# A change to a kernel

A Trainium2 kernel in raw Bass. Each change is traced through the code before it is run; then its result is given, and at the end why.

## The inputs

From the reference program:

~~~python
kernel_name = 'mk_seq_postln_d2_jaxref_r8_c25c16'
~~~

The reference program's inputs, by name, type and shape:

~~~text
L0_attn_x: float32 [8, 256, 128]
L0_attn_Wqkv: float32 [128, 384]
L0_attn_bqkv: float32 [384]
L0_attn_Wproj: float32 [128, 128]
L0_attn_bproj: float32 [128]
L0_ffn_W_exp: float32 [128, 512]
L0_ffn_b_exp: float32 [512]
L0_ffn_up_weights: float32 [9, 256, 2, 2]
L0_ffn_up_bias: float32 [512]
L0_ffn_down_weights: float32 [9, 256, 2, 2]
L0_ffn_W_con: float32 [512, 128]
L0_ffn_b_con: float32 [128]
L0_ffn_down_bias: float32 [128]
L1_attn_Wqa: float32 [128, 64]
L1_attn_Wqb: float32 [64, 128]
L1_attn_Wkva: float32 [128, 32]
L1_attn_Wkvb: float32 [32, 64]
L1_attn_Wout: float32 [128, 128]
L1_attn_bout: float32 [128]
L1_ffn_w_gate: int32 [384, 128]
L1_ffn_w_up: int32 [384, 128]
L1_ffn_w_down: int32 [128, 384]
~~~

## The kernel

This version passes the check below. Parts that the changes do not touch are left out, as marked.

~~~python
import numpy as np
import concourse.bass as bass
from concourse import mybir
from contextlib import ExitStack
NB = 8
T = 256
W = 128
P = 128
H = 16
D = W // H
TOK = NB * T
NT = TOK // P
QT = T // P
HU = 512
HC = HU // P
LOW = 7
HS = 384
SC = HS // P
DEQUANT = float(np.float32(1.0 / 127.0))
QLORA, KVLORA, KVH = 64, 32, 4
FT = 512
NF = TOK // FT
FS = FT // P
EPS = 1e-5
SCALE = float(D) ** -0.5
MASKED = -1e30
BATCHES = 2 * NB
HEADS = BATCHES * H
QUADS = HEADS // 4
STRIPS, GROUPS, STRIP = 4, 4, 32
ROWS, MAXROW = D, STRIP - 1
QK_RING, V_RING, E_RING, S_RING = 4, 3, 4, 3
VCOL, VPAD, BLOCK = 32, 264, 32
FAC = 2 ** (LOW + 1) - 2
LEAD = 14
AT_QK, AT_QKIN, AT_ROPE = (-34, -40, -44), -28, -34
AT_MT, AT_V, AT_PV = (-6, 2), ((-8, -2), (0, 0)), (12, 20)
AT_NORM, AT_ATT, AT_PROJ, AT_LN, AT_XT = 22, 24, 26, 28, 32
AT_UP1, AT_DN1, AT_LN1 = (34, 38, 44), 46, 56
AT_UP0, AT_GELU, AT_DN0, AT_LN0, AT_XT0 = (50, 54, 64, 66), 66, (70, 72), 74, 80
BXU, BXD, TURN, JOIN, BV, XB_AT, WF_AT, LATE = (4, 6), 16, 32, 22, 0, 14, 38, -2
FIRST, FINAL = AT_QK[2], HEADS + 44
STEPS = range(FIRST, FINAL, 2)
FIRST_AT, EARLY, FILL = (FIRST, -12, -8, -4), (None, -10, 2), 8
def batch_at(g, offset, layers=(0, 1)):
    b, rest = divmod(g - offset, H)
    return b if rest == 0 and 0 <= b < BATCHES and b // NB in layers else None
def by_layer(g, offsets):
    found = [batch_at(g, offsets[l], (l,)) for l in range(2)]
    return found[0] if found[0] is not None else found[1]
def projected_at(g):
    if g in EARLY:
        return EARLY.index(g)
    b = batch_at(g, AT_QK[2])
    if b is not None and len(EARLY) <= b < BATCHES - 1 and b % 2 == 1:
        return b
    b = by_layer(g, AT_QK)
    return b if b is not None and b >= len(EARLY) and (b % 2 == 0 or b == BATCHES - 1) else None
def values_at(g):
    for l in range(2):
        for parity in range(2):
            b = batch_at(g, AT_V[l][parity], (l,))
            if b is not None and b % 2 == parity:
                return b
    return None
def loads_of(b):
    return b // QK_RING + (1 if b % QK_RING else 0)
def half_at(g, offsets):
    for t in range(2):
        if (b := batch_at(g, offsets[t])) is not None:
            return 2 * b + t
    return None
def tile_at(g, offset):
    n, rest = divmod(g - offset, 2 * H)
    return n if rest == 0 and 0 <= n < NF else None
def block_kernel(nc, x_nat, x_t, ones, wfirst, bfirst, wqk0, wv0, bqk0, bv0, wproj, bproj, u0, d0, fac_u, fac_d, bfw, bup, bcon, bdown,
                 wqa_t, wqb, wkva_t, wkvb, wout, bout, rope_c, rope_s, wi_all, ident, causal, out):
    F32, I32 = mybir.dt.float32, mybir.dt.int32
    ALU = mybir.AluOpType
    ACT = mybir.ActivationFunctionType
    AX = mybir.AxisListType
    ctx = ExitStack()
    with ctx:
        def sb(name, shape, dt=F32):
            return ctx.enter_context(nc.sbuf_tensor(name, shape, dt))
        def sem(name):
            return ctx.enter_context(nc.semaphore(name))
        wfirst_sb = sb("wfirst_sb", [P, GROUPS, 2, W])
        bfirst_sb = sb("bfirst_sb", [P, GROUPS, 2])
# ... lines 90 to 123 left out
        mask_sb = sb("mask_sb", [P, T])
        half = sb("half", [P, FS])
        warm = sb("warm", [P, 1])
        xt = sb("xt", [P, TOK])
        xb = sb("xb", [P, NT, W])
        qk = sb("qk", [P, 2, 2, T])
        ry = sb("ry", [P, 2, T])
        rs = sb("rs", [P, 2, T])
        QK = sb("QK", [P, QK_RING, GROUPS, 2, T])
        V = sb("V", [P, V_RING, 4, VPAD])
        mx = sb("mx", [P, 2, QT, 8])
        mt = sb("mt", [8, 2, T])
        masked_s = sb("masked_s", [P, 2, T + P])
        E = sb("E", [P, E_RING, 4, 2 * T])
# ... lines 138 to 141 left out
        NA, N0, N1 = [{"r": sb(f"r_{k}", [P, n, W]), "stats": sb(f"stats_{k}", [P, n, 6]), "mv": sb(f"mv_{k}", [P, n, 2]),
                       "ve": sb(f"ve_{k}", [P, n]), "nm": sb(f"nm_{k}", [P, n]), "rstd": sb(f"rstd_{k}", [P, n]),
                       "ln": sb(f"ln_{k}", [P, 2, n, W])}
                      for k, n in (("a", QT), ("f", FS), ("g", QT))]
# ... lines 146 to 149 left out
        SM = [ctx.enter_context(nc.psum_tensor(f"SM{i}", [P, 512], F32)) for i in range(S_RING)]
        ST = [ctx.enter_context(nc.psum_tensor(f"ST{i}", [P, 512], F32)) for i in range(S_RING)]
        G = [ctx.enter_context(nc.psum_tensor(f"G{i}", [P, 512], F32)) for i in range(2)]
        ld = {n: sem(f"ld_{n}") for n in ("x0", "x", "first", "groups", "qk", "v", "id", "bf", "up", "bv", "bvc", "xb", "proj", "l1", "next", "rope", "gate")}
        zeros_ready, v_clean, half_ready = sem("zeros_ready"), sem("v_clean"), sem("half_ready")
        bv_ready, bproj_ready, xb0_ready, bnext_ready = sem("bv_ready"), sem("bproj_ready"), sem("xb0_ready"), sem("bnext_ready")
        last_ready = sem("last_ready")
        bv_ps, filled = sem("bv_ps"), sem("filled")
        idle_ready, first_ps, first_out = sem("idle_ready"), sem("first_ps"), sem("first_out")
        path_ready = [sem(f"path_ready{i}") for i in range(2)]
        mid_ready = sem("mid_ready")
        bx_ps, bx_out, bd_ps, bd_out = sem("bx_ps"), sem("bx_out"), sem("bd_ps"), sem("bd_out")
# ... lines 162 to 164 left out
        A = {n: sem(f"a_{n}") for n in (
# ... lines 166 to 170 left out
        F1 = {n: sem(f"f1_{n}") for n in (
            "up_ps", "th_ready", "hid_ready", "down_ps", "res_done", "var_ready", "ln_ready")}
        qk_in = [sem(f"qk_in{i}") for i in range(QK_RING)]
# ... lines 174 to 177 left out
        g_bank = {}
        block = ctx.enter_context(nc.Block())
        def over_partitions(vec):
            return vec.rearrange("(a n) -> a n", a=1).broadcast_to([P, W])
        def layer(b):
            return b // NB
        def place(m):
            b, h = divmod(m, H)
            return b, h // STRIPS, h % STRIPS
        @block.sync
        def _(sp):
            sp.dma_start(xt[:, 0:T], x_t[:, 0:T]).then_inc(ld["x0"], 16)
            sp.dma_start(wqk_sb[:, :, :], wqk0).then_inc(ld["qk"], 16)
            sp.dma_start(bqk_sb[:, :], bqk0).then_inc(ld["qk"], 16)
            sp.dma_start(xt[:, T:TOK], x_t[:, T:TOK]).then_inc(ld["x"], 16)
            sp.dma_start(id32[:, :], ident).then_inc(ld["id"], 16)
            sp.dma_start(wv_sb[:, :], wv0).then_inc(ld["v"], 16)
# ... lines 195 to 200 left out
            for b in range(1, QK_RING):
                sp.wait_ge(zeros_ready, b)
                sp.dma_start(QK[MAXROW:P:STRIP, b, :, 1, :], ones).then_inc(ones_in[b], 16)
            late = [(ld["xb"], xb[:, :, :], x_nat)]
            late += [(ld["next"], dst[:, :], over_partitions(src))
# ... lines 206 to 211 left out
            for g in STEPS:
                if (n := half_at(g - 2, AT_MT)) is not None:
                    b, t = divmod(n, 2)
                    sp.wait_ge(A["mt_ready"], n + 1)
                    sp.dma_start(QK[MAXROW:P:STRIP, b % QK_RING, 2 * t:2 * t + 2, 0, :], mt[:, n % 2, :]).then_inc(m_in[n % 4], 16)
                b = projected_at(g - 2)
                if b is None or layer(b) == 1:
                    b = batch_at(g, AT_QKIN, (1,))
                if b is not None and b != 1:
                    if layer(b) == 0:
                        sp.wait_ge(A["qk_out"], 2 * b)
                    else:
                        sp.wait_ge(A["rotated"], b - NB + 1)
                    if b < QK_RING:
                        sp.wait_ge(zeros_ready, b)
                    else:
                        sp.wait_ge(A["st_ps"], H * (b - QK_RING + 1))
                    for j in range(STRIPS):
                        sp.dma_start(QK[STRIP * j:STRIP * j + ROWS, b % QK_RING, :, :, :], qk[j:P:STRIPS, b % 2, :, :])\
                            .then_inc(qk_in[b % QK_RING], 16)
                if (b := projected_at(g - 2)) is not None and layer(b) == 1:
                    sp.wait_ge(A["y_out"], b - NB + 1)
                    if b > NB:
                        sp.wait_ge(A["rotated"], b - NB)
                    for lo in (0, P // 2):
                        hi = P // 2 - lo
                        sp.dma_start(rs[lo:lo + P // 2, :, :], ry[hi:hi + P // 2, :, :]).then_inc(swapped[b % 2], 16)
                if 0 <= (i := (g - LATE) // 2) < len(late):
                    loaded, dst, src = late[i]
# ... lines 241 to 248 left out
        def _(pe):
            claims = []
            last_reader = {}
            def claim(task, semaphore, value, g=0):
                banks = G + SM + ST if g >= HEADS else G
                i = len(claims) % len(banks)
                if i in last_reader:
                    pe.wait_ge(*last_reader[i])
                elif i >= len(G) + S_RING:
                    pe.wait_ge(A["exp_done"], HEADS)
                elif i >= len(G):
                    pe.wait_ge(A["max_done"], HEADS)
                claims.append(task)
                last_reader[i] = (semaphore, value)
                g_bank[task] = banks[i]
                return banks[i]
            def max_scores(m, c):
                b, r, j = place(m)
                if c == 1:
                    if b == 0 and j == 0:
                        pe.wait_ge(first_out, 2 * (r + 1))
                    elif m % H == 0:
                        pe.wait_ge(qk_in[b % QK_RING], 16 * STRIPS * loads_of(b))
                    if m >= S_RING:
                        pe.wait_ge(A["max_done"], m - S_RING + 1)
                rows = slice(STRIP * j, STRIP * j + MAXROW)
                q = QK[rows, b % QK_RING, r, 0, c * P:(c + 1) * P]
                if layer(b) == 0:
                    cols, keys = slice(c * T, (c + 1) * T), slice(0, T)
                else:
                    cols, keys = (slice(T, T + P), slice(0, P)) if c == 0 else (slice(0, T), slice(0, T))
                ins = nc.tensor.matmul(SM[m % S_RING][:, cols], q, QK[rows, b % QK_RING, r, 1, keys], start=True, stop=True)
                if c == 0:
                    ins.then_inc(A["sm_ps"], 1)
            def exp_scores(m, c):
                b, r, j = place(m)
                if c == 0:
                    if m % 8 == 0:
                        n = m // 8
                        pe.wait_ge(m_in[n % 4], 16 * (n // 4 + 1))
                    if m % H == 0 and 0 < b < QK_RING:
                        pe.wait_ge(ones_in[b], 16)
                    if m >= S_RING:
                        pe.wait_ge(A["exp_done"], m - S_RING + 1)
                    else:
                        pe.wait_ge(filled, m + FILL - S_RING + 1)
                rows = slice(STRIP * j, STRIP * (j + 1))
                q0 = c * P if layer(b) == 1 else 0
                ins = nc.tensor.matmul(ST[m % S_RING][:, c * T:(c + 1) * T - q0], QK[rows, b % QK_RING, r, 1, c * P:(c + 1) * P],
                                       QK[rows, b % QK_RING, r, 0, q0:T], start=True, stop=True)
                if c == 1:
                    ins.then_inc(A["st_ps"], 1)
            def filler(m, c):
                j = m % STRIPS
                rows = slice(STRIP * j, STRIP * j + MAXROW)
                if c == 0 and m >= S_RING - FILL:
                    pe.wait_ge(filled, m + FILL - S_RING + 1)
                ins = nc.tensor.matmul(ST[m % S_RING][:, c * T:(c + 1) * T], QK[rows, 0, 0, 1, c * P:(c + 1) * P],
                                       QK[rows, 0, 0, 0, :], start=True, stop=True)
                if c == 1:
                    ins.then_inc(filled, 1)
            def scores(g):
                for long in range(2):
                    for m in (g + LEAD, g + LEAD + 1):
                        if 0 <= m < HEADS:
                            max_scores(m, 1 - long)
                    for m in (g, g + 1):
                        if 0 <= m < HEADS:
                            exp_scores(m, long)
                        elif -FILL <= m < 0:
                            filler(m, long)
            pe.wait_ge(idle_ready, 1)
            for i in range(S_RING):
                nc.tensor.matmul(ST[i][:, :], idle[:, 0:P], idle[:, :], start=True, stop=True)
            for g in STEPS:
                scores(g)
                for r in range(GROUPS):
                    if g == FIRST_AT[r]:
                        bank = claim(("first", r), first_out, 2 * (r + 1))
                        if r == 0:
                            pe.wait_ge(ld["x0"], 16)
                            pe.wait_ge(ld["first"], 32)
                        elif r == 1:
                            pe.wait_ge(ld["groups"], 16)
                        for s in range(2):
                            ins = nc.tensor.matmul(bank[:, s * T:(s + 1) * T], wfirst_sb[:, r, s, :], xt[:, 0:T], start=True, stop=True)
                        ins.then_inc(first_ps, 1)
                if (n := half_at(g, AT_MT)) is not None:
                    bank = claim(("mt", n), A["mt_ready"], n + 1)
                    if n == 0:
                        pe.wait_ge(ld["id"], 16)
                    pe.wait_ge(A["max_done"], 8 * (n + 1))
                    for q in range(QT):
                        ins = nc.tensor.transpose(bank[0:8, q * P:(q + 1) * P], mx[:, n % 2, q, :], id32[:, :])
                    ins.then_inc(A["mt_ps"], 1)
                for c in range(HC):
                    if (n := tile_at(g, AT_UP0[c])) is not None:
# ... lines 346 to 350 left out
                        nc.tensor.matmul(bank[:, :], wup[:, c * P:(c + 1) * P], xt[:, n * FT:(n + 1) * FT],
                                         start=True, stop=True).then_inc(F0["up_ps"], 1)
                for c in range(SC):
                    if (b := batch_at(g, AT_UP1[c], (1,))) is not None:
                        i = b - NB
                        bank = claim(("up1", i, c), F1["hid_ready"], SC * i + c + 1, g)
                        if c == 0:
# ... lines 358 to 360 left out
                        for s in range(2):
                            ins = nc.tensor.matmul(bank[:, s * T:(s + 1) * T], wf[:, s, c * P:(c + 1) * P],
                                                   xt[:, i * T:(i + 1) * T], start=True, stop=True)
                        ins.then_inc(F1["up_ps"], 1)
                for half_tile in range(2):
                    if (n := tile_at(g, AT_DN0[half_tile])) is not None:
                        bank = claim(("dn0", n, half_tile), F0["res_done"], 2 * n + half_tile + 1)
                        if half_tile == 0:
                            pe.wait_ge(F0["hid_ready"], n + 1)
                            if n == 0:
                                pe.wait_ge(bd_out, 1)
# ... lines 372 to 377 left out
                if (b := batch_at(g, AT_DN1, (1,))) is not None:
                    i = b - NB
                    bank = claim(("dn1", i), F1["res_done"], i + 1, g)
                    pe.wait_ge(F1["hid_ready"], SC * (i + 1))
                    for q in range(QT):
                        for c in range(SC):
                            ins = nc.tensor.matmul(bank[:, q * W:(q + 1) * W], hid1[:, i % 2, c, q * P:(q + 1) * P],
                                                   wf[:, 2, c * W:(c + 1) * W], start=(c == 0), stop=(c == SC - 1))
                    ins.then_inc(F1["down_ps"], 1)
                if (b := batch_at(g, AT_PROJ)) is not None:
                    bank = claim(("proj", b), A["res_done"], b + 1, g)
# ... lines 389 to 397 left out
                if (b := batch_at(g, AT_XT)) is not None:
                    bank = claim(("xt", b), A["xt_ready"], b + 1, g)
                    pe.wait_ge(A["ln_ready"], b + 1)
                    for q in range(QT):
                        ins = nc.tensor.transpose(bank[:, q * P:(q + 1) * P], NA["ln"][:, b % 2, q, :], id32[:, :])
                    ins.then_inc(A["xt_ps"], 1)
                if (n := tile_at(g, AT_XT0)) is not None:
                    bank = claim(("xt0", n), F0["xt_ready"], n + 1)
# ... lines 406 to 435 left out
                if (n := half_at(g, AT_PV)) is not None:
                    b, t = divmod(n, 2)
                    bank = claim(("pv", n), A["turned"], n + 1, g)
                    if layer(b) == 0:
                        pe.wait_ge(A["exp_done"], 8 * (n + 1))
                    else:
                        pe.wait_ge(A["masked"], 4 * (n - 2 * NB + 1))
                    if t == 0:
                        pe.wait_ge(A["v_ready"], b + 1)
                    for e in range(2):
                        for k in range(QT):
                            q0 = k * P if layer(b) == 1 else 0
                            for j in range(STRIPS):
                                col = VPAD * 2 * k + 256 * e + VCOL * (STRIPS * t + j)
# ... lines 450 to 454 left out
                if g == BV:
                    bank = claim("bv", bproj_ready, 1)
                    pe.wait_ge(bv_ready, 1)
                    pe.wait_ge(ld["bv"], 32)
                    nc.tensor.matmul(bank[:, 0:W], bv_all[:, :], wproj_sb[:, :], start=True, stop=True).then_inc(bv_ps, 1)
                if g == JOIN:
                    bank = claim("join", wl1_ready, 1)
                    pe.wait_ge(ld["l1"], 64)
                    nc.tensor.matmul(bank[:, 0:W], wqa_sb[:, :], wqb_sb[:, :], start=True, stop=True)
                    nc.tensor.matmul(bank[:, W:3 * W], wkva_sb[:, :], wkvb_sb[:, :], start=True, stop=True).then_inc(wl1_ps, 1)
                for i in range(2):
                    if g == BXU[i]:
# ... lines 467 to 487 left out
        def _(act):
            act.dma_start(wfirst_sb[:, 0, :, :], wfirst[:, 0, :, :]).then_inc(ld["first"], 16)
            act.dma_start(bfirst_sb[:, :, :], bfirst).then_inc(ld["first"], 16)
            act.dma_start(wfirst_sb[:, 1:GROUPS, :, :], wfirst[:, 1:GROUPS, :, :]).then_inc(ld["groups"], 16)
            act.wait_ge(half_ready, 1)
            act.activation(warm[:, :], half[:, 0:1], ACT.Exp).then_inc(act_chain, 1)
            for g in STEPS:
                for m in (g, g + 1):
                    if 0 <= m < HEADS:
                        a, j = divmod(m, 4)
# ... lines 498 to 504 left out
                if (n := half_at(g, AT_MT)) is not None:
                    act.wait_ge(A["mt_ps"], n + 1)
                    if n >= 2:
                        act.wait_ge(m_in[(n - 2) % 4], 16 * ((n - 2) // 4 + 1))
                    act.activation(mt[:, n % 2, :], g_bank["mt", n][0:8, 0:T], ACT.Copy).then_inc(A["mt_ready"], 1)
                for c in range(SC):
                    if (b := batch_at(g, AT_UP1[c], (1,))) is not None:
                        i = SC * (b - NB) + c
                        act.wait_ge(F1["up_ps"], i + 1)
                        if i >= 2:
                            act.wait_ge(F1["hid_ready"], i - 1)
                        act.activation(th[:, i % 2, :], g_bank["up1", b - NB, c][:, 0:T], ACT.Tanh, scale=0.5)\
                            .then_inc(F1["th_ready"], 1)
                if (b := batch_at(g, AT_XT)) is not None:
                    act.wait_ge(A["xt_ps"], b + 1)
                    x0 = (b % NB) * T
                    act.activation(xt[:, x0:x0 + T], g_bank["xt", b][:, 0:T], ACT.Copy).then_inc(A["xt_ready"], 1)
                if (n := tile_at(g, AT_XT0)) is not None:
                    act.wait_ge(F0["xt_ps"], n + 1)
                    act.activation(xt[:, n * FT:(n + 1) * FT], g_bank["xt0", n][:, :], ACT.Copy).then_inc(F0["xt_ready"], 1)
                for r in range(GROUPS):
                    if g == FIRST_AT[r]:
                        act.wait_ge(first_ps, r + 1)
                        if r == 0:
                            act.wait_ge(ld["first"], 32)
                        for s in range(2):
                            act.activation(QK[:, 0, r, s, :], g_bank["first", r][:, s * T:(s + 1) * T], ACT.Identity,
                                           bias=bfirst_sb[:, r, s:s + 1]).then_inc(first_out, 1)
                if (b := projected_at(g)) is not None:
                    act.wait_ge(A["qk_ps"], b)
                    if layer(b) == 0:
                        if b >= 3:
                            act.wait_ge(qk_in[(b - 2) % QK_RING], 16 * STRIPS * loads_of(b - 2))
                        elif b == 1:
                            act.wait_ge(ld["qk"], 32)
                        for s in range(2):
                            act.activation(qk[:, b % 2, s, :], g_bank["qk", b][:, s * T:(s + 1) * T], ACT.Identity,
                                           bias=bqk_sb[:, s:s + 1]).then_inc(A["qk_out"], 1)
                        if b == 1:
                            act.wait_ge(A["qk_out"], 2)
                            act.wait_ge(zeros_ready, 1)
                            for j in range(STRIPS):
                                act.dma_start(QK[STRIP * j:STRIP * j + ROWS, 1, :, :, :], qk[j:P:STRIPS, 1, :, :]).then_inc(qk_in[1], 16)
                    else:
                        if b > NB:
                            act.wait_ge(A["rotated"], b - NB)
# ... lines 551 to 561 left out
                if (n := tile_at(g, AT_GELU)) is not None:
                    act.wait_ge(F0["pre_ready"], HC * (n + 1))
                    act.activation(hid0[:, :, :], hid0[:, :, :], ACT.Gelu).then_inc(F0["hid_ready"], 1)
                if g == JOIN:
                    act.wait_ge(wl1_ps, 1)
# ... lines 567 to 580 left out
        def _(dve):
            links = [0]
            def link(ins):
                links[0] += 1
                ins.then_inc(dve_chain, 1)
                dve.wait_ge(dve_chain, links[0])
            def statistics(N, first, n, var_ready):
                for s in range(first, first + n):
                    ins = nc.vector.bn_stats(N["stats"][:, s, :], N["r"][:, s, :])
                link(ins)
                for s in range(first, first + n):
                    ins = nc.vector.bn_aggr(N["mv"][:, s, :], N["stats"][:, s, :])
                ins.then_inc(var_ready, 1)
            nc.vector.memset(idle[:, :], 0.0).then_inc(idle_ready, 1)
            def normalise_last(N, parity, ln_ready):
                for s in range(QT):
                    ins = nc.vector.tensor_scalar(N["ln"][:, parity, s, :], N["r"][:, s, :], N["mv"][:, s, 0:1],
                                                  N["rstd"][:, s:s + 1], ALU.subtract, ALU.mult)
                ins.then_inc(ln_ready, 1)
            nc.vector.memset(V[:, :, :, :], 0.0).then_inc(v_clean, 1)
            dve.wait_ge(v_clean, 1)
            for e in range(2):
                for x in range(2):
                    ones = V[:, :, 2 * x + e, :][:, :, 16 - 7 * e:16 - 7 * e + 8 * VCOL - 15]
                    ins = nc.vector.memset(ones[:, :, 0:8 * VCOL - 15:VCOL], 1.0)
                ins.then_inc(v_clean, 1)
            for g in STEPS:
                for m in (g + LEAD, g + LEAD + 1):
                    if not 0 <= m < HEADS:
                        continue
                    b, r, j = place(m)
                    n = m // 8
                    i = 2 * j + r % 2
                    dve.wait_ge(A["sm_ps"], m + 1)
                    if m % 8 == 0 and n >= 2:
                        dve.wait_ge(A["mt_ps"], n - 1)
                    bank = SM[m % S_RING]
                    if layer(b) == 0:
                        ins = nc.vector.tensor_reduce(mx[:, n % 2, :, i], bank[:, :].rearrange("p (q k) -> p q k", q=QT),
                                                      AX.X, ALU.max, negate=True)
                    else:
                        if m == NB * H:
                            dve.wait_ge(ld["rope"], 48)
                        if m >= NB * H + 2:
                            dve.wait_ge(A["max_done"], m - 1)
                        for q, lo, hi in ((1, 0, T), (0, T, T + P)):
                            ins = nc.vector.tensor_tensor_reduce(
                                out=masked_s[:, m % 2, lo:hi], in0=bank[:, lo:hi], in1=mask_sb[:, T + lo - hi:T], scale=-1.0,
                                scalar=3.0e38, op0=ALU.add, op1=ALU.min, accum_out=mx[:, n % 2, q, i:i + 1])
                    ins.then_inc(A["max_done"], 1)
                if (b := batch_at(g, AT_NORM)) is not None:
                    dve.wait_ge(A["turned"], 2 * (b + 1))
                    if b:
                        dve.wait_ge(A["at_ready"], b)
                    found = turned[:, :, :].rearrange("p t (x c) -> p (t x) c", c=BLOCK)
                    nc.vector.reciprocal(rec[:, :, :], found[:, :, 2 * D:2 * D + 2]).then_inc(A["rec_ready"], 1)
                if (b := batch_at(g, AT_ATT)) is not None:
                    dve.wait_ge(A["at_ready"], b + 1)
# ... lines 639 to 649 left out
                        nc.vector.tensor_scalar(hid0[:, c, :], g_bank["up0", n, c][:, :], bhid[:, c:c + 1], None, ALU.add)\
                            .then_inc(F0["pre_ready"], 1)
                for c in range(SC):
                    if (b := batch_at(g, AT_UP1[c], (1,))) is not None:
                        i = SC * (b - NB) + c
                        bank = g_bank["up1", b - NB, c]
                        dve.wait_ge(F1["th_ready"], i + 1)
                        if c == 0 and b >= NB + 2:
                            dve.wait_ge(F1["down_ps"], b - NB - 1)
                        if i >= 2:
                            dve.wait_ge(F1["hid_ready"], i - 1)
                        link(nc.vector.scalar_tensor_tensor(out=gated[:, i % 2, :], in0=th[:, i % 2, :], scalar=1.0,
                                                            in1=bank[:, 0:T], op0=ALU.add, op1=ALU.mult))
                        nc.vector.tensor_tensor(hid1[:, b % 2, c, :], bank[:, T:2 * T], gated[:, i % 2, :], ALU.mult)\
                            .then_inc(F1["hid_ready"], 1)
                for half_tile in range(2):
                    if (n := tile_at(g, AT_DN0[half_tile])) is not None:
                        i = 2 * n + half_tile
                        dve.wait_ge(F0["down_ps"], i + 1)
                        dve.wait_ge(A["xb_ready"], 2 * (n + 1))
                        if n:
                            dve.wait_ge(F0["ln_ready"], n)
                        part = slice(2 * half_tile, 2 * half_tile + 2)
                        nc.vector.tensor_tensor(N0["r"][:, part, :], g_bank["dn0", n, half_tile][:, 0:T].rearrange("p (s w) -> p s w", s=2),
                                                xb[:, 2 * i:2 * i + 2, :], ALU.add).then_inc(F0["res_done"], 1)
                        dve.wait_ge(F0["res_done"], i + 1)
                        statistics(N0, 2 * half_tile, 2, F0["var_ready"])
                if (b := batch_at(g, AT_DN1, (1,))) is not None:
                    i = b - NB
                    dve.wait_ge(F1["down_ps"], i + 1)
                    dve.wait_ge(A["ln_ready"], b + 1)
                    if i:
                        dve.wait_ge(F1["ln_ready"], i)
                    nc.vector.tensor_tensor(N1["r"][:, :, :], g_bank["dn1", i][:, 0:T].rearrange("p (q w) -> p q w", q=QT),
                                            NA["ln"][:, b % 2, :, :], ALU.add).then_inc(F1["res_done"], 1)
                    dve.wait_ge(F1["res_done"], i + 1)
                    statistics(N1, 0, QT, F1["var_ready"])
                    if b == BATCHES - 1:
                        dve.wait_ge(last_ready, 2)
                        dve.wait_ge(stored[i % 2], 16 * (i // 2))
                        normalise_last(N1, i % 2, F1["ln_ready"])
                if (b := batch_at(g, AT_PROJ)) is not None:
# ... lines 692 to 696 left out
                    if b:
                        dve.wait_ge(A["ln_ready"], b)
                    x0 = QT * (b % NB)
                    nc.vector.tensor_tensor(NA["r"][:, :, :], g_bank["proj", b][:, 0:T].rearrange("p (q w) -> p q w", q=QT),
                                            xb[:, x0:x0 + QT, :], ALU.add).then_inc(A["res_done"], 1)
                    dve.wait_ge(A["res_done"], b + 1)
                    statistics(NA, 0, QT, A["var_ready"])
                    if b == BATCHES - 1:
                        dve.wait_ge(last_ready, 1)
                        dve.wait_ge(A["xt_ps"], b - 1)
                        dve.wait_ge(F1["res_done"], b - NB - 1)
                        normalise_last(NA, b % 2, A["ln_ready"])
                if (n := half_at(g, AT_PV)) is not None:
                    b, t = divmod(n, 2)
                    dve.wait_ge(A["pv_ps"], n + 1)
                    if b:
                        dve.wait_ge(A["at_ready"], b)
                    nc.vector.transpose(turned[:, t, :], g_bank["pv", n][:, 0:T]).then_inc(A["turned"], 1)
                if g == BV - 2:
                    dve.wait_ge(ld["id"], 16)
                    dve.wait_ge(ld["bvc"], 16)
                    nc.vector.tensor_scalar(bv_all[:, :], id32[:, :], 0.0, bv_sb[:, 0:1], ALU.mult, ALU.add).then_inc(bv_ready, 1)
                if g == BV:
                    dve.wait_ge(bv_ps, 1)
                    nc.vector.tensor_tensor(bproj_sb[:, :], g_bank["bv"][:, 0:W], bproj_sb[:, :], ALU.add).then_inc(bproj_ready, 1)
        @block.gpsimd
        def _(pool):
            links = [0]
            def link(ins):
                links[0] += 1
                ins.then_inc(pool_chain, 1)
                pool.wait_ge(pool_chain, links[0])
            def inverse(N, n):
                link(nc.gpsimd.tensor_scalar(N["ve"][:, :], N["mv"][:, :, 1], 1.0, EPS, ALU.mult, ALU.add))
                return nc.gpsimd.tensor_tensor(N["rstd"][:, :], N["ve"][:, :], half[:, 0:n], ALU.pow)
            def normalise(N, n, parity, ln_ready):
                nc.gpsimd.tensor_scalar(N["nm"][:, :], N["mv"][:, :, 0], -1.0, 0.0, ALU.mult, ALU.add)
                link(inverse(N, n))
                for s in range(n):
                    ins = nc.gpsimd.tensor_scalar(N["ln"][:, parity, s, :], N["r"][:, s, :], N["nm"][:, s:s + 1],
                                                  N["rstd"][:, s:s + 1], ALU.add, ALU.mult)
                ins.then_inc(ln_ready, 1)
# ... lines 739 to 751 left out
            def mix(src, dst, c, stage, n, done):
                def weight(i, chunks=slice(0, HC)):
                    w = bfw_sb[:, c, stage, i, chunks].unsqueeze(2)
                    return w.broadcast_to([P, w.shape[1], n])
                nc.gpsimd.tensor_tensor(own[:, :, 0:n], src, weight(0), ALU.mult)
                pairs = (slice(0, HC, 2), slice(1, HC, 2)) if stage == 0 else (slice(0, 2), slice(2, HC))
                for here, there in (pairs, pairs[::-1]):
                    ins = nc.gpsimd.tensor_tensor(other[:, here, 0:n], src[:, there], weight(1, here), ALU.mult)
                link(ins)
                ins = nc.gpsimd.tensor_tensor(dst, own[:, :, 0:n], other[:, :, 0:n], ALU.add)
                ins.then_inc(done, 1)
# ... lines 763 to 854 left out
def _features():
    d, h = np.meshgrid(np.concatenate([np.arange(0, D, 2), np.arange(1, D, 2)]), np.arange(H), indexing="ij")
    return d.ravel(), h.ravel()
def _value_order():
    e, s, j, d = (x.ravel() for x in np.meshgrid(np.arange(2), np.arange(2), np.arange(STRIPS), np.arange(D), indexing="ij"))
    j2, s2, e2, d2 = (x.ravel() for x in np.meshgrid(np.arange(STRIPS), np.arange(2), np.arange(2), np.arange(D), indexing="ij"))
    return (8 * s + 4 * e + j, d), (8 * s2 + 4 * e2 + j2) * D + d2
# ... lines 862 to 887 left out
def _pair_layout(up_weights, down_weights):
    f = np.arange(HU)
    out = np.empty((HU, 2, 2, 2), np.float32)
    for i in range(2):
        s = LOW + i
        k, j = (f >> (s + 1) << s) + f % (1 << s), f >> s & 1
        out[:, 0, i, 0], out[:, 0, i, 1] = up_weights[s, k, j, j], up_weights[s, k, j, 1 - j]
        out[:, 1, i, 0], out[:, 1, i, 1] = down_weights[s, k, j, j], down_weights[s, k, 1 - j, j]
    return out.reshape(HC, P, 2, 2, 2).transpose(1, 2, 3, 4, 0)
def _arrays(a):
    d, h = _features()
    (vh, vd), rows = _value_order()
# ... lines 900 to 907 left out
    for s, cols in enumerate((q, k)):
# ... lines 909 to 935 left out
_ORDER = ["x_nat", "x_t", "ones", "wfirst", "bfirst", "wqk0", "wv0", "bqk0", "bv0", "wproj", "bproj", "u0", "d0", "fac_u", "fac_d", "bfw", "bup", "bcon",
          "bdown", "wqa_t", "wqb", "wkva_t", "wkvb", "wout", "bout", "rope_c", "rope_s", "wi_all", "ident", "causal"]
def kernel(**inputs):
    import concourse.bacc as bacc
    from concourse.bass_utils import run_bass_kernel_spmd
    arrays = _arrays({k: np.asarray(v) for k, v in inputs.items()})
    arrays = {k: np.ascontiguousarray(arrays[k]) for k in _ORDER}
    nc = bacc.Bacc("TRN2", target_bir_lowering=False, num_devices=1)
    args = [nc.dram_tensor(k, v.shape, mybir.dt.from_np(v.dtype), kind="ExternalInput").ap() for k, v in arrays.items()]
    out = nc.dram_tensor("out", (P, NT, W), mybir.dt.float32, kind="ExternalOutput").ap()
    block_kernel(nc, *args, out)
    res = run_bass_kernel_spmd(nc, [arrays], core_ids=[0]).results[0]["out"]
    return res.transpose(1, 0, 2).reshape(NB, T, W)
~~~

## The check

Each version is built for the chip and then run in the instruction-level simulator with its race detector on. The run must end, and the outputs must be finite and agree with the reference within bounds. A version can fail by a data race, a semaphore race, a deadlock, NaN or inf, wrong values, a read of memory that it has not written, or a refusal by the build. The simulator fills memory that was never written with NaN and refuses most reads of bytes that still belong to an earlier tile. The race detector takes semaphore waits and drains, with what follows from them, as order. Queue order serves between TensorE's matmuls and transposes, except in the row-tile case below; on another engine it does not order a compute instruction's write after an earlier compute instruction's read, whatever the distance. It also counts as data races, when nothing orders them, two engines on one PSUM bank and 32-partition quadrant, reads included; two matmuls from different row tiles of one tiling mode into one bank and quadrant; and two Pool instructions in which different Q7 cores both read or both write the same 16 partitions, the cores being counted from each operand's start partition. A wait on an engine's compute instruction covers its earlier compute instructions. Most reads of SBUF or PSUM bytes last written under another tensor's name are refused, padding included.

## Change 1, to the kernel above

~~~diff
--- before.py
+++ after.py
@@ -37,11 +37,13 @@
 AT_MT, AT_V, AT_PV = (-6, 2), ((-8, -2), (0, 0)), (12, 20)
 AT_NORM, AT_ATT, AT_PROJ, AT_LN, AT_XT = 22, 24, 26, 28, 32
 AT_UP1, AT_DN1, AT_LN1 = (34, 38, 44), 46, 56
+LAST_UP1, LAST_GATED = (34, 38, 40), (38, 40, 44)
 AT_UP0, AT_GELU, AT_DN0, AT_LN0, AT_XT0 = (50, 54, 64, 66), 66, (70, 72), 74, 80
 BXU, BXD, TURN, JOIN, BV, XB_AT, WF_AT, LATE = (4, 6), 16, 32, 22, 0, 14, 38, -2
-FIRST, FINAL = AT_QK[2], HEADS + 44
+AHEAD = 2 * STRIPS
+FIRST, FINAL = AHEAD - LEAD, HEADS + 44
 STEPS = range(FIRST, FINAL, 2)
-FIRST_AT, EARLY, FILL = (FIRST, -12, -8, -4), (None, -10, 2), 8
+EARLY, EARLY_V, FILL = (None, FIRST, 2), FIRST + 2, 6
 def batch_at(g, offset, layers=(0, 1)):
     b, rest = divmod(g - offset, H)
     return b if rest == 0 and 0 <= b < BATCHES and b // NB in layers else None
@@ -57,10 +59,12 @@
     b = by_layer(g, AT_QK)
     return b if b is not None and b >= len(EARLY) and (b % 2 == 0 or b == BATCHES - 1) else None
 def values_at(g):
+    if g == EARLY_V:
+        return 0
     for l in range(2):
         for parity in range(2):
             b = batch_at(g, AT_V[l][parity], (l,))
-            if b is not None and b % 2 == parity:
+            if b and b % 2 == parity:
                 return b
     return None
 def loads_of(b):
@@ -70,6 +74,9 @@
         if (b := batch_at(g, offsets[t])) is not None:
             return 2 * b + t
     return None
+def up1_at(g, c, last=LAST_UP1):
+    b = batch_at(g, AT_UP1[c], (1,))
+    return BATCHES - 2 if g - last[c] == H * (BATCHES - 2) else b if b != BATCHES - 2 else None
 def tile_at(g, offset):
     n, rest = divmod(g - offset, 2 * H)
     return n if rest == 0 and 0 <= n < NF else None
@@ -155,7 +162,7 @@
         bv_ready, bproj_ready, xb0_ready, bnext_ready = sem("bv_ready"), sem("bproj_ready"), sem("xb0_ready"), sem("bnext_ready")
         last_ready = sem("last_ready")
         bv_ps, filled = sem("bv_ps"), sem("filled")
-        idle_ready, first_ps, first_out = sem("idle_ready"), sem("first_ps"), sem("first_out")
+        idle_ready, first_ps, first_out, first_keys = sem("idle_ready"), sem("first_ps"), sem("first_out"), sem("first_keys")
         path_ready = [sem(f"path_ready{i}") for i in range(2)]
         mid_ready = sem("mid_ready")
         bx_ps, bx_out, bd_ps, bd_out = sem("bx_ps"), sem("bx_out"), sem("bd_ps"), sem("bd_out")
@@ -181,6 +188,9 @@
             return vec.rearrange("(a n) -> a n", a=1).broadcast_to([P, W])
         def layer(b):
             return b // NB
+        keys_bank = ST[S_RING - 1]
+        def max_bank(m):
+            return (SM + ST)[m % (2 * S_RING)] if m < AHEAD else SM[m % S_RING]
         def place(m):
             b, h = divmod(m, H)
             return b, h // STRIPS, h % STRIPS
@@ -217,7 +227,7 @@
                 b = projected_at(g - 2)
                 if b is None or layer(b) == 1:
                     b = batch_at(g, AT_QKIN, (1,))
-                if b is not None and b != 1:
+                if b is not None:
                     if layer(b) == 0:
                         sp.wait_ge(A["qk_out"], 2 * b)
                     else:
@@ -262,22 +272,37 @@
                 last_reader[i] = (semaphore, value)
                 g_bank[task] = banks[i]
                 return banks[i]
+            def project_group(r):
+                bank = claim(("first", r), first_out, 2 * r + 1)
+                if r == 0:
+                    pe.wait_ge(ld["x0"], 16)
+                    pe.wait_ge(ld["first"], 32)
+                elif r == 1:
+                    pe.wait_ge(ld["groups"], 16)
+                for s in range(2):
+                    to = keys_bank if r == 0 and s == 1 else bank
+                    ins = nc.tensor.matmul(to[:, s * T:(s + 1) * T], wfirst_sb[:, r, s, :], xt[:, 0:T], start=True, stop=True)
+                ins.then_inc(first_ps, 1)
             def max_scores(m, c):
                 b, r, j = place(m)
                 if c == 1:
                     if b == 0 and j == 0:
-                        pe.wait_ge(first_out, 2 * (r + 1))
+                        pe.wait_ge(first_out, 2 * r + 1)
+                        if r == 0:
+                            pe.wait_ge(first_keys, 1)
                     elif m % H == 0:
                         pe.wait_ge(qk_in[b % QK_RING], 16 * STRIPS * loads_of(b))
-                    if m >= S_RING:
+                    if m >= AHEAD:
                         pe.wait_ge(A["max_done"], m - S_RING + 1)
+                    elif m >= 2 * S_RING:
+                        pe.wait_ge(A["max_done"], m - 2 * S_RING + 1)
                 rows = slice(STRIP * j, STRIP * j + MAXROW)
                 q = QK[rows, b % QK_RING, r, 0, c * P:(c + 1) * P]
                 if layer(b) == 0:
                     cols, keys = slice(c * T, (c + 1) * T), slice(0, T)
                 else:
                     cols, keys = (slice(T, T + P), slice(0, P)) if c == 0 else (slice(0, T), slice(0, T))
-                ins = nc.tensor.matmul(SM[m % S_RING][:, cols], q, QK[rows, b % QK_RING, r, 1, keys], start=True, stop=True)
+                ins = nc.tensor.matmul(max_bank(m)[:, cols], q, QK[rows, b % QK_RING, r, 1, keys], start=True, stop=True)
                 if c == 0:
                     ins.then_inc(A["sm_ps"], 1)
             def exp_scores(m, c):
@@ -301,8 +326,11 @@
             def filler(m, c):
                 j = m % STRIPS
                 rows = slice(STRIP * j, STRIP * j + MAXROW)
-                if c == 0 and m >= S_RING - FILL:
-                    pe.wait_ge(filled, m + FILL - S_RING + 1)
+                if c == 0:
+                    if m == -FILL:
+                        pe.wait_ge(A["max_done"], 2 * S_RING)
+                    elif m >= S_RING - FILL:
+                        pe.wait_ge(filled, m + FILL - S_RING + 1)
                 ins = nc.tensor.matmul(ST[m % S_RING][:, c * T:(c + 1) * T], QK[rows, 0, 0, 1, c * P:(c + 1) * P],
                                        QK[rows, 0, 0, 0, :], start=True, stop=True)
                 if c == 1:
@@ -320,19 +348,16 @@
             pe.wait_ge(idle_ready, 1)
             for i in range(S_RING):
                 nc.tensor.matmul(ST[i][:, :], idle[:, 0:P], idle[:, :], start=True, stop=True)
+            project_group(0)
+            project_group(1)
+            for r in range(2):
+                for c in (1, 0):
+                    for m in range(STRIPS * r, STRIPS * (r + 1)):
+                        max_scores(m, c)
+            project_group(2)
+            project_group(3)
             for g in STEPS:
                 scores(g)
-                for r in range(GROUPS):
-                    if g == FIRST_AT[r]:
-                        bank = claim(("first", r), first_out, 2 * (r + 1))
-                        if r == 0:
-                            pe.wait_ge(ld["x0"], 16)
-                            pe.wait_ge(ld["first"], 32)
-                        elif r == 1:
-                            pe.wait_ge(ld["groups"], 16)
-                        for s in range(2):
-                            ins = nc.tensor.matmul(bank[:, s * T:(s + 1) * T], wfirst_sb[:, r, s, :], xt[:, 0:T], start=True, stop=True)
-                        ins.then_inc(first_ps, 1)
                 if (n := half_at(g, AT_MT)) is not None:
                     bank = claim(("mt", n), A["mt_ready"], n + 1)
                     if n == 0:
@@ -351,7 +376,7 @@
                         nc.tensor.matmul(bank[:, :], wup[:, c * P:(c + 1) * P], xt[:, n * FT:(n + 1) * FT],
                                          start=True, stop=True).then_inc(F0["up_ps"], 1)
                 for c in range(SC):
-                    if (b := batch_at(g, AT_UP1[c], (1,))) is not None:
+                    if (b := up1_at(g, c)) is not None:
                         i = b - NB
                         bank = claim(("up1", i, c), F1["hid_ready"], SC * i + c + 1, g)
                         if c == 0:
@@ -378,9 +403,11 @@
                 if (b := batch_at(g, AT_DN1, (1,))) is not None:
                     i = b - NB
                     bank = claim(("dn1", i), F1["res_done"], i + 1, g)
-                    pe.wait_ge(F1["hid_ready"], SC * (i + 1))
+                    pe.wait_ge(F1["hid_ready"], SC * (i + 1) - (1 if b == BATCHES - 1 else 0))
                     for q in range(QT):
                         for c in range(SC):
+                            if q == 0 and c == SC - 1 and b == BATCHES - 1:
+                                pe.wait_ge(F1["hid_ready"], SC * (i + 1))
                             ins = nc.tensor.matmul(bank[:, q * W:(q + 1) * W], hid1[:, i % 2, c, q * P:(q + 1) * P],
                                                    wf[:, 2, c * W:(c + 1) * W], start=(c == 0), stop=(c == SC - 1))
                     ins.then_inc(F1["down_ps"], 1)
@@ -439,10 +466,12 @@
                     if layer(b) == 0:
                         pe.wait_ge(A["exp_done"], 8 * (n + 1))
                     else:
-                        pe.wait_ge(A["masked"], 4 * (n - 2 * NB + 1))
+                        pe.wait_ge(A["masked"], 4 * (n - 2 * NB + 1) - (2 if n == 2 * BATCHES - 1 else 0))
                     if t == 0:
                         pe.wait_ge(A["v_ready"], b + 1)
                     for e in range(2):
+                        if e == 1 and n == 2 * BATCHES - 1:
+                            pe.wait_ge(A["masked"], 4 * (n - 2 * NB + 1))
                         for k in range(QT):
                             q0 = k * P if layer(b) == 1 else 0
                             for j in range(STRIPS):
@@ -491,6 +520,13 @@
             act.dma_start(wfirst_sb[:, 1:GROUPS, :, :], wfirst[:, 1:GROUPS, :, :]).then_inc(ld["groups"], 16)
             act.wait_ge(half_ready, 1)
             act.activation(warm[:, :], half[:, 0:1], ACT.Exp).then_inc(act_chain, 1)
+            for r in range(GROUPS):
+                act.wait_ge(first_ps, r + 1)
+                if r == 0:
+                    act.wait_ge(ld["first"], 32)
+                for s in range(1 if r == 0 else 2):
+                    act.activation(QK[:, 0, r, s, :], g_bank["first", r][:, s * T:(s + 1) * T], ACT.Identity,
+                                   bias=bfirst_sb[:, r, s:s + 1]).then_inc(first_out, 1)
             for g in STEPS:
                 for m in (g, g + 1):
                     if 0 <= m < HEADS:
@@ -508,7 +544,7 @@
                         act.wait_ge(m_in[(n - 2) % 4], 16 * ((n - 2) // 4 + 1))
                     act.activation(mt[:, n % 2, :], g_bank["mt", n][0:8, 0:T], ACT.Copy).then_inc(A["mt_ready"], 1)
                 for c in range(SC):
-                    if (b := batch_at(g, AT_UP1[c], (1,))) is not None:
+                    if (b := up1_at(g, c)) is not None:
                         i = SC * (b - NB) + c
                         act.wait_ge(F1["up_ps"], i + 1)
                         if i >= 2:
@@ -522,14 +558,6 @@
                 if (n := tile_at(g, AT_XT0)) is not None:
                     act.wait_ge(F0["xt_ps"], n + 1)
                     act.activation(xt[:, n * FT:(n + 1) * FT], g_bank["xt0", n][:, :], ACT.Copy).then_inc(F0["xt_ready"], 1)
-                for r in range(GROUPS):
-                    if g == FIRST_AT[r]:
-                        act.wait_ge(first_ps, r + 1)
-                        if r == 0:
-                            act.wait_ge(ld["first"], 32)
-                        for s in range(2):
-                            act.activation(QK[:, 0, r, s, :], g_bank["first", r][:, s * T:(s + 1) * T], ACT.Identity,
-                                           bias=bfirst_sb[:, r, s:s + 1]).then_inc(first_out, 1)
                 if (b := projected_at(g)) is not None:
                     act.wait_ge(A["qk_ps"], b)
                     if layer(b) == 0:
@@ -540,11 +568,6 @@
                         for s in range(2):
                             act.activation(qk[:, b % 2, s, :], g_bank["qk", b][:, s * T:(s + 1) * T], ACT.Identity,
                                            bias=bqk_sb[:, s:s + 1]).then_inc(A["qk_out"], 1)
-                        if b == 1:
-                            act.wait_ge(A["qk_out"], 2)
-                            act.wait_ge(zeros_ready, 1)
-                            for j in range(STRIPS):
-                                act.dma_start(QK[STRIP * j:STRIP * j + ROWS, 1, :, :, :], qk[j:P:STRIPS, 1, :, :]).then_inc(qk_in[1], 16)
                     else:
                         if b > NB:
                             act.wait_ge(A["rotated"], b - NB)
@@ -604,30 +627,37 @@
                     ones = V[:, :, 2 * x + e, :][:, :, 16 - 7 * e:16 - 7 * e + 8 * VCOL - 15]
                     ins = nc.vector.memset(ones[:, :, 0:8 * VCOL - 15:VCOL], 1.0)
                 ins.then_inc(v_clean, 1)
+            def maximum(m):
+                b, r, j = place(m)
+                n = m // 8
+                i = 2 * j + r % 2
+                dve.wait_ge(A["sm_ps"], m + 1)
+                if m % 8 == 0 and n >= 2:
+                    dve.wait_ge(A["mt_ps"], n - 1)
+                bank = max_bank(m)
+                if layer(b) == 0:
+                    ins = nc.vector.tensor_reduce(mx[:, n % 2, :, i], bank[:, :].rearrange("p (q k) -> p q k", q=QT),
+                                                  AX.X, ALU.max, negate=True)
+                else:
+                    if m == NB * H:
+                        dve.wait_ge(ld["rope"], 48)
+                    if m >= NB * H + 2:
+                        dve.wait_ge(A["max_done"], m - 1)
+                    for q, lo, hi in ((1, 0, T), (0, T, T + P)):
+                        ins = nc.vector.tensor_tensor_reduce(
+                            out=masked_s[:, m % 2, lo:hi], in0=bank[:, lo:hi], in1=mask_sb[:, T + lo - hi:T], scale=-1.0,
+                            scalar=3.0e38, op0=ALU.add, op1=ALU.min, accum_out=mx[:, n % 2, q, i:i + 1])
+                ins.then_inc(A["max_done"], 1)
+            dve.wait_ge(first_ps, 1)
+            dve.wait_ge(ld["first"], 32)
+            nc.vector.tensor_scalar(QK[:, 0, 0, 1, :], keys_bank[:, T:2 * T], bfirst_sb[:, 0, 1:2], None, ALU.add)\
+                .then_inc(first_keys, 1)
+            for m in range(AHEAD):
+                maximum(m)
             for g in STEPS:
                 for m in (g + LEAD, g + LEAD + 1):
-                    if not 0 <= m < HEADS:
-                        continue
-                    b, r, j = place(m)
-                    n = m // 8
-                    i = 2 * j + r % 2
-                    dve.wait_ge(A["sm_ps"], m + 1)
-                    if m % 8 == 0 and n >= 2:
-                        dve.wait_ge(A["mt_ps"], n - 1)
-                    bank = SM[m % S_RING]
-                    if layer(b) == 0:
-                        ins = nc.vector.tensor_reduce(mx[:, n % 2, :, i], bank[:, :].rearrange("p (q k) -> p q k", q=QT),
-                                                      AX.X, ALU.max, negate=True)
-                    else:
-                        if m == NB * H:
-                            dve.wait_ge(ld["rope"], 48)
-                        if m >= NB * H + 2:
-                            dve.wait_ge(A["max_done"], m - 1)
-                        for q, lo, hi in ((1, 0, T), (0, T, T + P)):
-                            ins = nc.vector.tensor_tensor_reduce(
-                                out=masked_s[:, m % 2, lo:hi], in0=bank[:, lo:hi], in1=mask_sb[:, T + lo - hi:T], scale=-1.0,
-                                scalar=3.0e38, op0=ALU.add, op1=ALU.min, accum_out=mx[:, n % 2, q, i:i + 1])
-                    ins.then_inc(A["max_done"], 1)
+                    if m < HEADS:
+                        maximum(m)
                 if (b := batch_at(g, AT_NORM)) is not None:
                     dve.wait_ge(A["turned"], 2 * (b + 1))
                     if b:
@@ -650,7 +680,7 @@
                         nc.vector.tensor_scalar(hid0[:, c, :], g_bank["up0", n, c][:, :], bhid[:, c:c + 1], None, ALU.add)\
                             .then_inc(F0["pre_ready"], 1)
                 for c in range(SC):
-                    if (b := batch_at(g, AT_UP1[c], (1,))) is not None:
+                    if (b := up1_at(g, c, LAST_GATED)) is not None:
                         i = SC * (b - NB) + c
                         bank = g_bank["up1", b - NB, c]
                         dve.wait_ge(F1["th_ready"], i + 1)
@@ -662,6 +692,12 @@
                                                             in1=bank[:, 0:T], op0=ALU.add, op1=ALU.mult))
                         nc.vector.tensor_tensor(hid1[:, b % 2, c, :], bank[:, T:2 * T], gated[:, i % 2, :], ALU.mult)\
                             .then_inc(F1["hid_ready"], 1)
+                if g == H * (BATCHES - 1) + AT_LN:
+                    b = BATCHES - 1
+                    dve.wait_ge(last_ready, 1)
+                    dve.wait_ge(A["xt_ps"], b - 1)
+                    dve.wait_ge(F1["res_done"], b - NB - 1)
+                    normalise_last(NA, b % 2, A["ln_ready"])
                 for half_tile in range(2):
                     if (n := tile_at(g, AT_DN0[half_tile])) is not None:
                         i = 2 * n + half_tile
@@ -701,11 +737,6 @@
                                             xb[:, x0:x0 + QT, :], ALU.add).then_inc(A["res_done"], 1)
                     dve.wait_ge(A["res_done"], b + 1)
                     statistics(NA, 0, QT, A["var_ready"])
-                    if b == BATCHES - 1:
-                        dve.wait_ge(last_ready, 1)
-                        dve.wait_ge(A["xt_ps"], b - 1)
-                        dve.wait_ge(F1["res_done"], b - NB - 1)
-                        normalise_last(NA, b % 2, A["ln_ready"])
                 if (n := half_at(g, AT_PV)) is not None:
                     b, t = divmod(n, 2)
                     dve.wait_ge(A["pv_ps"], n + 1)
~~~

### Trace

1. Hunks in order.
- Constants: `FIRST` = 8 − 14 = −6 (was −44), `EARLY` = (None, −6, 2), `EARLY_V` = −4, `FILL` = 6, `LAST_UP1`, `LAST_GATED`.
- `values_at`: batch 0 moves from g = −8 to −4.
- `up1_at`: own times for batch 14.
- New semaphore `first_keys`.
- `keys_bank` = ST[2]; `max_bank` gives heads 0–7 the banks SM0, SM1, SM2, ST0, ST1, ST2, SM0, SM1.
- SP: the batch 1 `qk` → `QK` DMAs move here from ACT.
- PE: `project_group`, new `max_scores` and `filler` waits, a prologue, `up1_at`, split waits on `hid_ready` and `masked`.
- ACT: the first projection is evacuated in a prologue, one copy for r = 0.
- DVE: `maximum`, a `tensor_scalar` into `QK[:, 0, 0, 1, :]`, gating at `LAST_GATED`, `normalise_last(NA…)` moved to g = 268.

2. Are the `first_out` counts right? ACT increments once for r = 0 and twice for each other group: 1, 3, 5, 7 after r = 0…3, which is `2 * r + 1`. The claims are G0, G1, G0, G1. Group 2 waits `first_out` ≥ 1 and group 3 ≥ 3, the reads of those banks. At g = −6 the `mt` claim (G0) waits 5 and the following claim (G1) waits 7. `max_scores` waits 1, 3, 5, 7 at m = 0, 4, 8, 12. All match.

3. The keys of group 0. PE writes G0[0:256], then ST2[256:512] with `then_inc(first_ps, 1)`. DVE waits `first_ps` ≥ 1 and `ld["first"]` ≥ 32, then reads ST2 while ACT reads G0: different banks. One PSUM tensor input plus an SBUF pointer scalar is legal; the Trainium skill, "PSUM — Partial Sum Buffer", allows one PSUM tensor input on VectorE and does not count pointer scalars. Can head 5 overwrite ST2 too early? `pe.wait_ge(first_keys, 1)` stands before head 0, so before head 5. The same wait orders every PE read of these keys, and through `st_ps` ≥ 16 the batch 4 DMA into slot 0.

4. Prologue maxima. r = 0 issues c = 1 for m = 0…3, then c = 0, raising `sm_ps` to 4; each head has its own bank. The warm-up matmul into ST0 precedes `first_ps`, which reaches PE again through `first_out` ≥ 1. For r = 1, m = 6 (SM0, row tile 2) waits `max_done` ≥ 1, the read of head 0 (row tile 0); m = 7 (SM1) waits ≥ 2. Could these block? They need only `sm_ps` ≥ 2, already issued under r = 0. No cycle.

5. Handover to the three-bank ring. m = 8 → SM2, last held by head 2, waits 6. m = 9 → SM0, head 6, waits 7. m = 10 → SM1, head 7, waits 8. m = 11 → SM2, head 8, waits 9. Each wait reaches the last reader. DVE's loop starts at g + 14 = 8, so no head is skipped or repeated, and `max_bank(m)` is common to both engines.

6. Fillers. m = −6, −5, −4 write ST0, ST1, ST2, last read by DVE for heads 3, 4, 5. `pe.wait_ge(A["max_done"], 2 * S_RING)` at m = −6 covers all three reads and the row-tile writes behind them. m = −3, −2, −1 wait `filled` ≥ 1, 2, 3, the filler three back in the same bank. `exp_scores` 0, 1, 2 wait 4, 5, 6; six fillers exist, each finished in an earlier step. Fillers read rows 0–30 of a strip, the `mt` DMA writes row 31: disjoint.

7. Work lost with steps −44…−8? The printed negative offsets for batch 0 are `AT_V[0][0]` = −8, replaced by `EARLY_V`, and `AT_MT[0]` = −6, still in range. `LATE` = −2 and `BV - 2` = −2 remain. `projected_at` gives 1 at −6, 2 at 2, 3 at 4 (48 − 44), 4 at 30. At g = −4 the value claim takes G0 and waits `mt_ready` ≥ 1, which ACT raises at −6 after `mt_ps`, itself needing `max_done` ≥ 8 from the prologue. The PE and ACT value code and the Pool loop are left out.

8. Batch 1 DMAs on SP. At g = −4, after the `mt` DMA, SP waits `qk_out` ≥ 2 and `zeros_ready` ≥ 1, the two waits the removed ACT block carried. Four DMAs give `qk_in[1]` = 64; PE waits 16·4·`loads_of(1)` = 64 at m = 16, and ACT waits 64 before rewriting `qk[:, 1]` at b = 3. The `ones` DMA touches row 31, these rows 0–7.

9. Batch 14 up-projection, base 224. PE and ACT run c at 258, 262, 264; DVE at 262, 264, 268; i = 18, 19, 20. Does the override hide another batch? 262 − 34, 264 − 38 and 264 − 44 are not multiples of 16, so none is displaced, and `b != BATCHES - 2` removes the old times. ACT's write of `th[:, 0]` at i = 20 waits `hid_ready` ≥ 19, raised by DVE at 262 after reading `th[:, 0]` for i = 18. That DVE step needs `th_ready` ≥ 19 from ACT at 258. The dependencies all point to earlier steps.

10. Can three up banks be live together? From g = 256 `claim` cycles over eight banks. Printed claims: xt14, up c0, pv31, up c1, up c2, proj15, dn1 14, xt15. Each reuse waits on the reader eight claims back, an earlier step; a first use of SM or ST waits `max_done` or `exp_done` ≥ 256, complete by g = 254. ACT and DVE on one up bank stay ordered by `th_ready`.

11. Moved `normalise_last`. 240 + 28 = 268 is even and below `FINAL` = 300. It keeps its three waits: `last_ready` ≥ 1, `xt_ps` ≥ 14 (PE's read of `ln[:, 1]` for b = 13) and `F1["res_done"]` ≥ 6 (DVE's read at 254). It follows the statistics at 266. Its new neighbour, gating c = 2, needs only PE and ACT work from 264. The consumers of `ln_ready` = 16 are at 272 and 286. The Pool line raising `last_ready` is left out.

12. Split waits. For b = 15, i = 7: `hid_ready` ≥ 23 covers `hid1` chunks 0 and 1, and the wait for 24 precedes the first c = 2 matmul. For n = 31: `masked` ≥ 62 before e = 0 and 64 before e = 1. Four increments per eight heads make two per quad, so 62 leaves the last quad open; `_value_order` has head `8 * s + 4 * e + j`, so e = 0 is the first quad. The `E` operand and the `masked` increments are left out.

13. Weighing. No printed line shows an unordered access, a miscount or a cycle. The riskiest new accesses are the borrowing of ST0–ST2 for heads 3–5 and of ST2 for the keys, closed by `pe.wait_ge(first_keys, 1)` and `pe.wait_ge(A["max_done"], 2 * S_RING)`. The remaining doubt lies in the left-out `masked` and Pool code. The version is expected to pass.

Verdict before the run: it passes the check (chance of passing: 85 in 100).

### Result

The version passed the check. It also gave the right result on a Trainium2 chip.

## Why change 1 passed

A near version failed with a data race:

~~~text
PsumBankConflict: PSUM bank conflict (core 0): DVE READ(G0) and the earlier Activation READ(G0) both use PSUM bank 6, partitions 0-31, and nothing orders them: the earlier instruction is Activation instruction #5 and engine DVE is only synchronized with Activation instructions through #0.
Prior Instruction I-3184 : ACT Activation wait:S[ld_first]>=32 out=[dt.float32@QK_set:[[8192, 128], [1, 256]]] in=[dt.float32@G0_set:[[512, 128], [1, 256]], dt.float32@bfirst_sb_set:[[8, 128], [1, 1]], 1, 0] func=ActivationFunctionType.Identity  update:S[first_out]++1
[cut]
~~~

From that version to this one:

~~~diff
--- before.py
+++ after.py
@@ -189,4 +189,5 @@
         def layer(b):
             return b // NB
+        keys_bank = ST[S_RING - 1]
         def max_bank(m):
             return (SM + ST)[m % (2 * S_RING)] if m < AHEAD else SM[m % S_RING]
@@ -280,5 +281,6 @@
                     pe.wait_ge(ld["groups"], 16)
                 for s in range(2):
-                    ins = nc.tensor.matmul(bank[:, s * T:(s + 1) * T], wfirst_sb[:, r, s, :], xt[:, 0:T], start=True, stop=True)
+                    to = keys_bank if r == 0 and s == 1 else bank
+                    ins = nc.tensor.matmul(to[:, s * T:(s + 1) * T], wfirst_sb[:, r, s, :], xt[:, 0:T], start=True, stop=True)
                 ins.then_inc(first_ps, 1)
             def max_scores(m, c):
@@ -649,5 +651,5 @@
             dve.wait_ge(first_ps, 1)
             dve.wait_ge(ld["first"], 32)
-            nc.vector.tensor_scalar(QK[:, 0, 0, 1, :], g_bank["first", 0][:, T:2 * T], bfirst_sb[:, 0, 1:2], None, ALU.add)\
+            nc.vector.tensor_scalar(QK[:, 0, 0, 1, :], keys_bank[:, T:2 * T], bfirst_sb[:, 0, 1:2], None, ALU.add)\
                 .then_inc(first_keys, 1)
             for m in range(AHEAD):
~~~

The change splits the evacuation of the first projection of group 0 over two engines: ACT copies the queries from `g_bank["first", r][:, s * T:(s + 1) * T]`, DVE adds the bias to the keys. Both wait only on `first_ps` ≥ 1 and `ld["first"]` ≥ 32, so nothing orders one against the other.

The rule: two engines may not access one PSUM bank and quadrant unordered, reads and disjoint columns included. The Trainium skill, "PSUM — Partial Sum Buffer", states it, and the message agrees. The near version wrote both halves into G0; ACT read G0 columns 0–255 (I-3184) and DVE read `g_bank["first", 0][:, T:2 * T]`, columns 256–511 of the same bank, hence "DVE READ(G0) and the earlier Activation READ(G0) both use PSUM bank 6". In the original kernel ACT alone read both halves, so no second engine read that result.

`to = keys_bank if r == 0 and s == 1 else bank` sends the keys to ST[2], and DVE reads `keys_bank[:, T:2 * T]`: different banks. The borrowed bank is next written by head 5 (`max_bank(5)`), behind `pe.wait_ge(first_keys, 1)`, and later by filler m = −4, behind `pe.wait_ge(A["max_done"], 2 * S_RING)`. The chip run was also right.

The trace in hindsight. The forecast was right. Step 3 decided it: DVE reads ST2 while ACT reads G0, and `first_keys` protects ST2 against head 5. In step 10 the sentence on a first use of SM or ST is true: `last_reader` holds only indices 0 and 1 before g = 256, so indices 2–7 take the `max_done` or `exp_done` wait. "Each reuse waits on the reader eight claims back" is too broad: the first reuse of G0 and of G1 from g = 256 waits on a reader from the two-bank cycle, and its distance depends on a claim count that lies partly in left-out lines. The order holds all the same, since `pe.wait_ge(*last_reader[i])` names the bank's last reader at any distance. The list of printed claims also stops short: the up-projection of batch 15 (g = 274, 278, 284) and its dn1 (286) follow xt15. Steps 7, 11 and 12 rested on left-out value, Pool, `E` and `masked` code; step 12 inferred two `masked` increments per quad from the wait's own formula, and the quad that e = 0 reads from `_value_order`. The pass settles those doubts for this schedule.

To carry over. When the evacuation of one matmul result is split between ScalarE and VectorE, check that the two halves lie in different PSUM banks or different 32-partition quadrants, or are ordered by a wait, since disjoint columns and read-only access do not help. Then check that the borrowed bank's next writer waits for the new reader.
